# A change to a kernel

A Trainium2 kernel in raw Bass. Each change is traced through the code before it is run; then its result is given, and at the end why.

## The inputs

From the reference program:

~~~python
kernel_name = 'mk_dlrm_tower_d1_rec_r8_f150d3'
~~~

The reference program's inputs, by name, type and shape:

~~~text
dense_ctx: float32 [512, 16]
ids: int32 [512, 39]
tbl_0: float32 [12500, 16]
tbl_1: float32 [125000, 16]
tbl_2: float32 [1250, 16]
tbl_3: float32 [1000, 16]
tbl_4: float32 [1250, 16]
tbl_5: float32 [1000, 16]
tbl_6: float32 [12500, 16]
tbl_7: float32 [1250, 16]
tbl_8: float32 [1250, 16]
tbl_9: float32 [125000, 16]
tbl_10: float32 [1250, 16]
tbl_11: float32 [1000, 16]
tbl_12: float32 [125000, 16]
tbl_13: float32 [12500, 16]
tbl_14: float32 [125000, 16]
tbl_15: float32 [1250, 16]
tbl_16: float32 [125000, 16]
tbl_17: float32 [125000, 16]
tbl_18: float32 [1000, 16]
tbl_19: float32 [1000, 16]
tbl_20: float32 [125000, 16]
tbl_21: float32 [1000, 16]
tbl_22: float32 [1250, 16]
tbl_23: float32 [1250, 16]
tbl_24: float32 [125000, 16]
tbl_25: float32 [125000, 16]
tbl_26: float32 [1250, 16]
tbl_27: float32 [125000, 16]
tbl_28: float32 [1250, 16]
tbl_29: float32 [125000, 16]
tbl_30: float32 [1250, 16]
tbl_31: float32 [12500, 16]
tbl_32: float32 [12500, 16]
tbl_33: float32 [1250, 16]
tbl_34: float32 [1000, 16]
tbl_35: float32 [125000, 16]
tbl_36: float32 [1250, 16]
tbl_37: float32 [1250, 16]
tbl_38: float32 [12500, 16]
W_top1: float32 [272, 512]
b_top1: float32 [512]
W_top2: float32 [512, 256]
b_top2: float32 [256]
W_top3: float32 [256, 1]
L0_rec_W0: float32 [1521, 128]
L0_rec_W1: float32 [2496, 128]
L0_rec_W2: float32 [2496, 128]
L0_rec_b0: float32 [128]
L0_rec_b1: float32 [128]
L0_rec_b2: float32 [128]
~~~

## The kernel

This version passes the check below.

~~~python
from contextlib import ExitStack
import numpy as np
import concourse.bass as bass
from concourse import mybir
F32 = mybir.dt.float32
I32 = mybir.dt.int32
ALU = mybir.AluOpType
ACT = mybir.ActivationFunctionType
AX = mybir.AxisListType
B, F, D = 512, 39, 16
S = 128
G = S // 2
CB = 32
N = CB * D
CH = B // CB
FG = 128 // CB
NG = -(-F // FG)
LAST = (F - (NG - 1) * FG) * CB
WRAP_G = 5
XROWS = F + WRAP_G * FG
R = F // 2 + 1
P0 = 3 * F
T0 = -(-R // 3)
K0_LAST = (R - 3 * (T0 - 1)) * F
T1 = -(-F // 2)
K1_LAST = (F - 2 * (T1 - 1)) * G
T1_LO = T1 // 2
GT = 4
RING = 3
H1, H2 = 512, 256
ZD = 2 * S
DC = 16
TILES = [T0, T1, T1]
KLAST = [K0_LAST, K1_LAST, K1_LAST]
GROUPS = [-(-t // GT) for t in TILES]
PER_CHUNK = sum(GROUPS)
def first_group(layer, c):
    lead = GROUPS[0] + GROUPS[1] + GROUPS[0]
    if layer == 1:
        return c * PER_CHUNK + GROUPS[0]
    if layer == 2:
        if isinstance(c, int) and c == CH - 1:
            return CH * PER_CHUNK - GROUPS[2]
        return c * PER_CHUNK + lead
    if isinstance(c, int) and c == 0:
        return 0
    return c * PER_CHUNK + lead - PER_CHUNK - GROUPS[0]
def run_steps(eng, step):
    step(0, 0, 0)
    step(1, 0, 0)
    step(0, 1, 1)
    with eng.Fori(0, CH - 2, 2) as c0:
        for u in range(2):
            step(2, c0 + u, u)
            step(1, c0 + (u + 1), (u + 1) % 2)
            step(0, c0 + (u + 2), u)
    step(2, CH - 2, 0)
    step(1, CH - 1, 1)
    step(2, CH - 1, 1)
def group_slot(layer, par, gi):
    base = first_group(layer, par + 2)
    return (base + gi) % RING
assert PER_CHUNK % RING == 0 and CH % 2 == 0
def build(nc, tables, ids, offs, dense, w0a, w0b, w1, w2, wt1, wt2, cols, out):
    with ExitStack() as ctx:
        def sb(name, shape, dt=F32):
            return ctx.enter_context(nc.sbuf_tensor(name, shape, dt))
        def psum(name, shape):
            return ctx.enter_context(nc.psum_tensor(name, shape, F32))
        def sem(name):
            return ctx.enter_context(nc.semaphore(name))
        xt = nc.dram_tensor("xt_scratch", (CH, XROWS, N), F32, kind="Internal").ap()
        ids_sb = sb("ids_sb", [128, CH * NG], I32)
        offs_sb = sb("offs_sb", [128, NG], I32)
        idx_sb = sb("idx_sb", [128, 2, NG], I32)
        gath = sb("gath", [128, 2, NG, D])
        w0_sb = sb("w0_sb", [128, T0, S])
        w0b_sb = sb("w0b_sb", [128, T0, S])
        w1_sb = sb("w1_sb", [128, T1, S])
        w2_sb = sb("w2_sb", [128, T1, S])
        w_sb = [w0_sb, w1_sb, w2_sb]
        cols_sb = sb("cols_sb", [128, 3 + H1 // 128 + 2 * (H2 // 128)])
        bias = cols_sb[:, 0:3]
        bt1_sb = cols_sb[:, 3:3 + H1 // 128]
        bt2_sb = cols_sb[:, 3 + H1 // 128:3 + (H1 + H2) // 128]
        wt3_sb = cols_sb[:, 3 + (H1 + H2) // 128:3 + (H1 + 2 * H2) // 128]
        base = sb("base", [128, 2, N])
        rot = sb("rot", [128, 2, T0, N])
        xrep = sb("xrep", [128, 2, T1, N])
        z = sb("z", [128, RING, GT, N])
        h = sb("h", [128, 2, N])
        direct = sb("direct", [128, 3, N])
        zt = sb("zt", [128, 4, B])
        wt1_sb = sb("wt1_sb", [128, 4, H1])
        wt2_sb = sb("wt2_sb", [128, H1 // 128, H2])
        m1 = z[:, 0, 0:H1 // 128, :]
        m2 = z[:, 1, 0:H2 // 128, :]
        y_sb = sb("y_sb", [1, B])
        acc = [psum(f"acc{i}", [128, N]) for i in range(3)]
        pm = [psum(f"pm{i}", [128, B]) for i in range(H1 // 128)]
        s_ids = sem("s_ids")
        s_idx = sem("s_idx")
        s_w0 = sem("s_w0")
        s_w0zero = sem("s_w0zero")
        s_w0fold = sem("s_w0fold")
        s_w = [None, sem("s_w1"), sem("s_w2")]
        s_cols = sem("s_cols")
        s_wt = sem("s_wt")
        s_gathered = [sem(f"s_gathered{i}") for i in range(2)]
        s_stored = [sem(f"s_stored{i}") for i in range(2)]
        s_rot = [sem(f"s_rot{i}") for i in range(2)]
        s_xlo = [sem(f"s_xlo{i}") for i in range(2)]
        s_xhi = [sem(f"s_xhi{i}") for i in range(2)]
        s_zready = sem("s_zready")
        s_zused = sem("s_zused")
        s_hready = [None, sem("s_hready1"), sem("s_hready2")]
        s_evac = [sem(f"s_evac{i}") for i in range(3)]
        s_summed = [sem(f"s_summed{i}") for i in range(3)]
        s_m1 = sem("s_m1")
        s_m1r = sem("s_m1r")
        s_m2 = sem("s_m2")
        s_m2r = sem("s_m2r")
        s_y = sem("s_y")
        s_yc = sem("s_yc")
        s_out = sem("s_out")
        block = ctx.enter_context(nc.Block())
        @block.gpsimd
        def _(pool):
            pool.wait_ge(s_ids, 32)
            nc.gpsimd.memset(w0b_sb[0:64, 0, :], 0.0).then_inc(s_w0zero, 1)
            def gather(c, slot):
                nc.gpsimd.tensor_tensor(idx_sb[:, slot, :], ids_sb[:, bass.ds(c * NG, NG)], offs_sb[:, :],
                                        ALU.add).then_inc(s_idx, 1)
                pool.wait_ge(s_idx, c + 1)
                pool.nop(nofuse=True)
                for j in range(NG):
                    p = 128 if j < NG - 1 else LAST
                    nc.gpsimd.indirect_dma_start(
                        gath[0:p, slot, j, :], None, tables,
                        bass.IndirectOffsetOnAxis(ap=idx_sb[0:p, slot, j:j + 1], axis=0),
                    ).then_inc(s_gathered[slot], 16)
            gather(0, 0)
            gather(1, 1)
            with pool.Fori(1, CH // 2) as i:
                for u in range(2):
                    pool.wait_ge(s_stored[u], i * 48)
                    gather(i * 2 + u, u)
        @block.sync
        def _(sp):
            sp.dma_start(ids_sb[:, :], ids).then_inc(s_ids, 16)
            sp.dma_start(offs_sb[:, :], offs).then_inc(s_ids, 16)
            def store(c, slot, n):
                sp.wait_ge(s_gathered[slot], n * (16 * NG))
                g = gath[:, slot, :, :]
                m = (NG - 1) * FG
                sp.dma_start(xt[c, 0:m, :].rearrange("(j q) (b d) -> (q b) j d", q=FG, d=D),
                             g[:, 0:NG - 1, :]).then_inc(s_stored[slot], 16)
                sp.dma_start(xt[c, m:F, :].rearrange("q (b d) -> (q b) d", d=D),
                             g[0:LAST, NG - 1, :]).then_inc(s_stored[slot], 16)
                sp.dma_start(xt[c, F:XROWS, :].rearrange("(j q) (b d) -> (q b) j d", q=FG, d=D),
                             g[:, 0:WRAP_G, :]).then_inc(s_stored[slot], 16)
            def fields(c, first, dims):
                return bass.AP(tensor=xt.tensor, offset=c * (XROWS * N) + first * N,
                               ap=[[n * N, count] for n, count in dims] + [[1, N]])
            def load_rot(c, slot):
                for j in range(3):
                    nt = (R - j + 2) // 3
                    sp.dma_start(base[j * F:(j + 1) * F, slot, :], fields(c, 0, [[1, F]])).then_inc(s_rot[slot], 16)
                    sp.dma_start(rot[j * F:(j + 1) * F, slot, 0:nt, :],
                                 fields(c, j, [[1, F], [3, nt]])).then_inc(s_rot[slot], 16)
            def load_x(c, slot, lo):
                t0, t1 = (0, T1_LO) if lo else (T1_LO, T1)
                for half in range(2):
                    tn = t1 if half == 0 or t1 < T1 else (F // 2)
                    sp.dma_start(xrep[half * G:(half + 1) * G, slot, t0:tn, :],
                                 fields(c, 2 * t0 + half, [[0, G], [2, tn - t0]])
                                 ).then_inc((s_xlo if lo else s_xhi)[slot], 16)
            store(0, 0, 1)
            store(1, 1, 1)
            sp.dma_start(w0_sb[0:P0, 0:T0 - 1, :], w0a[0:P0 * (T0 - 1), :].rearrange("(t p) s -> p t s", p=P0)
                         ).then_inc(s_w0, 16)
            sp.dma_start(w0_sb[0:K0_LAST, T0 - 1, :], w0a[P0 * (T0 - 1):, :]).then_inc(s_w0, 16)
            sp.wait_ge(s_w0zero, 1)
            sp.dma_start(w0b_sb[F:P0, 0, :], w0b[0:2 * F, :]).then_inc(s_w0, 16)
            sp.dma_start(w0b_sb[0:P0, 1:T0 - 1, :],
                         w0b[2 * F:2 * F + P0 * (T0 - 2), :].rearrange("(t p) s -> p t s", p=P0)
                         ).then_inc(s_w0, 16)
            sp.dma_start(w0b_sb[0:K0_LAST, T0 - 1, :], w0b[2 * F + P0 * (T0 - 2):, :]).then_inc(s_w0, 16)
            for l, w in ((1, w1), (2, w2)):
                full = (T1 - 1) * 128
                sp.dma_start(w_sb[l][:, 0:T1 - 1, :], w[0:full, :].rearrange("(t p) s -> p t s", p=128)
                             ).then_inc(s_w[l], 16)
                sp.dma_start(w_sb[l][0:K1_LAST, T1 - 1, :], w[full:, :]).then_inc(s_w[l], 16)
                if l == 1:
                    sp.dma_start(cols_sb[:, :], cols).then_inc(s_cols, 16)
                    for u in range(2):
                        sp.wait_ge(s_stored[u], 48)
                        load_rot(u, u)
                        load_x(u, u, True)
                        load_x(u, u, False)
            sp.dma_start(wt1_sb[G:128, 0, :], wt1[0:G, :]).then_inc(s_wt, 16)
            sp.dma_start(wt1_sb[G:128, 1, :], wt1[G:2 * G, :]).then_inc(s_wt, 16)
            sp.dma_start(wt1_sb[:, 2, :], wt1[2 * G:ZD, :]).then_inc(s_wt, 16)
            sp.dma_start(wt1_sb[0:DC, 3, :], wt1[ZD:ZD + DC, :]).then_inc(s_wt, 16)
            sp.dma_start(zt[0:DC, 3, :], dense).then_inc(s_wt, 16)
            sp.dma_start(wt2_sb[:, :, :], wt2.rearrange("(k p) n -> p k n", p=128)).then_inc(s_wt, 16)
            with sp.Fori(1, CH // 2) as i:
                for u in range(2):
                    c = i * 2 + u
                    store(c, u, i + 1)
                    sp.wait_ge(s_stored[u], i * 48 + 48)
                    sp.wait_ge(s_zready, first_group(1, c - 2))
                    load_rot(c, u)
                    sp.wait_ge(s_zready, first_group(2, c - 2) + (T1_LO - 1) // GT + 1)
                    load_x(c, u, True)
                    sp.wait_ge(s_zready, first_group(2, c - 2) + GROUPS[2])
                    load_x(c, u, False)
            sp.wait_ge(s_yc, 1)
            sp.dma_start(out.rearrange("b o -> o b"), y_sb[:, :]).then_inc(s_out, 16)
            sp.wait_ge(s_out, 16)
        @block.vector
        def _(dve):
            dve.wait_ge(s_w0zero, 1)
            dve.wait_ge(s_w0, 80)
            nc.vector.tensor_tensor(w0_sb[0:P0, 0:T0 - 1, :], w0_sb[0:P0, 0:T0 - 1, :],
                                    w0b_sb[0:P0, 0:T0 - 1, :], ALU.add).then_inc(s_w0fold, 1)
            nc.vector.tensor_tensor(w0_sb[0:K0_LAST, T0 - 1, :], w0_sb[0:K0_LAST, T0 - 1, :],
                                    w0b_sb[0:K0_LAST, T0 - 1, :], ALU.add).then_inc(s_w0fold, 1)
            def sum_over_d(layer, c, n):
                p0 = 0 if layer == 2 else G
                dve.wait_ge(s_evac[layer], n)
                nc.vector.tensor_reduce(
                    zt[p0:128, layer, bass.ds(c * CB, CB)],
                    direct[p0:128, layer, :].rearrange("p (b d) -> p b d", d=D),
                    AX.X, ALU.add).then_inc(s_summed[layer], 1)
            def step(layer, c, par):
                first = first_group(layer, c)
                for gi in range(GROUPS[layer]):
                    n = first + gi
                    if not isinstance(n, int) or n >= RING:
                        dve.wait_ge(s_zused, n - (RING - 1))
                    if gi == 0:
                        if layer == 0:
                            dve.wait_ge(s_rot[par], rot_count(c, par))
                        else:
                            dve.wait_ge(s_hready[layer], c + 1)
                            if layer == 1:
                                dve.wait_ge(s_xlo[par], x_count(c, par))
                    if gi == T1_LO // GT and layer == 1:
                        dve.wait_ge(s_xhi[par], x_count(c, par))
                    slot = group_slot(layer, par, gi) if not isinstance(n, int) else n % RING
                    last = min(GT, TILES[layer] - gi * GT)
                    for k in range(last):
                        t = gi * GT + k
                        p = (P0 if layer == 0 else 128) if t < TILES[layer] - 1 else KLAST[layer]
                        if layer == 0:
                            a, b = rot[0:p, par, t, :], base[0:p, par, :]
                        else:
                            a, b = xrep[0:p, par, t, :], h[0:p, layer - 1, :]
                        ins = nc.vector.tensor_tensor(z[0:p, slot, k, :], a, b, ALU.mult)
                    ins.then_inc(s_zready, 1)
                    if layer == 2 and gi == 1:
                        sum_over_d(1, c, c + 1)
                    if layer == 1 and gi == 1:
                        sum_over_d(0, c, c + 1)
                    if layer == 1 and gi == GROUPS[1] - 1 and not (isinstance(c, int) and c == 0):
                        sum_over_d(2, c - 1, c)
            def x_count(c, par):
                return (c - par) * 16 + 32
            def rot_count(c, par):
                return (c - par) * (8 * 6) + 16 * 6
            run_steps(dve, step)
            sum_over_d(2, CH - 1, CH)
            dve.wait_ge(s_y, 1)
            nc.vector.tensor_copy(y_sb[:, :], acc[2][0:1, :]).then_inc(s_yc, 1)
        @block.tensor
        def _(pe):
            pe.wait_ge(s_w0fold, 2)
            def step(layer, c, par):
                first = first_group(layer, c)
                if isinstance(c, int) and c == 0 and layer > 0:
                    pe.wait_ge(s_w[layer], 32)
                if not (isinstance(c, int) and c == 0):
                    pe.wait_ge(s_evac[layer], c)
                for gi in range(GROUPS[layer]):
                    n = first + gi
                    pe.wait_ge(s_zready, n + 1)
                    if layer == 2 and gi == 0 and par == 0 and not isinstance(c, int):
                        pe.wait_ge(s_w[2], 32)
                    slot = group_slot(layer, par, gi) if not isinstance(n, int) else n % RING
                    for k in range(min(GT, TILES[layer] - gi * GT)):
                        t = gi * GT + k
                        p = (P0 if layer == 0 else 128) if t < TILES[layer] - 1 else KLAST[layer]
                        mm = nc.tensor.matmul(acc[layer][:, :], w_sb[layer][0:p, t, :], z[0:p, slot, k, :],
                                              start=(t == 0), stop=(t == TILES[layer] - 1))
                    mm.then_inc(s_zused, 1)
            run_steps(pe, step)
            pe.wait_ge(s_wt, 16 * 6)
            pe.wait_ge(s_cols, 16)
            pe.wait_ge(s_summed[0], CH)
            pe.wait_ge(s_summed[1], CH)
            for m in range(H1 // 128):
                ms = slice(m * 128, (m + 1) * 128)
                nc.tensor.matmul(pm[m][:, :], wt1_sb[0:DC, 3, ms], zt[0:DC, 3, :], start=True, stop=False)
                for k in range(2):
                    nc.tensor.matmul(pm[m][:, :], wt1_sb[G:128, k, ms], zt[G:128, k, :], start=False, stop=False)
            pe.wait_ge(s_summed[2], CH)
            for m in range(H1 // 128):
                nc.tensor.matmul(pm[m][:, :], wt1_sb[:, 2, m * 128:(m + 1) * 128], zt[:, 2, :],
                                 start=False, stop=True).then_inc(s_m1, 1)
            for k in range(H1 // 128):
                pe.wait_ge(s_m1r, k + 1)
                for m in range(H2 // 128):
                    mm = nc.tensor.matmul(acc[m][:, :], wt2_sb[:, k, m * 128:(m + 1) * 128], m1[:, k, :],
                                          start=(k == 0), stop=(k == H1 // 128 - 1))
                    if k == H1 // 128 - 1:
                        mm.then_inc(s_m2, 1)
            pe.wait_ge(s_evac[2], CH)
            for k in range(H2 // 128):
                pe.wait_ge(s_m2r, k + 1)
                mm = nc.tensor.matmul(acc[2][0:1, :], wt3_sb[:, k:k + 1], m2[:, k, :],
                                      start=(k == 0), stop=(k == H2 // 128 - 1))
            mm.then_inc(s_y, 1)
        @block.scalar
        def _(act):
            act.wait_ge(s_cols, 16)
            def step(layer, c, par):
                first = first_group(layer, c)
                act.wait_ge(s_zused, first + GROUPS[layer])
                if layer < 2:
                    nc.scalar.activation(h[0:G, layer, :], acc[layer][0:G, :], ACT.Relu,
                                         bias=bias[0:G, layer:layer + 1])
                    nc.scalar.activation(h[G:128, layer, :], acc[layer][0:G, :], ACT.Relu,
                                         bias=bias[0:G, layer:layer + 1]).then_inc(s_hready[layer + 1], 1)
                if not (isinstance(c, int) and c == 0):
                    act.wait_ge(s_summed[layer], c)
                p0 = 0 if layer == 2 else G
                nc.scalar.activation(direct[p0:128, layer, :], acc[layer][p0:128, :], ACT.Relu,
                                     bias=bias[p0:128, layer:layer + 1]).then_inc(s_evac[layer], 1)
            run_steps(act, step)
            for m in range(H1 // 128):
                act.wait_ge(s_m1, m + 1)
                nc.scalar.activation(m1[:, m, :], pm[m][:, :], ACT.Relu, bias=bt1_sb[:, m:m + 1]).then_inc(s_m1r, 1)
            for m in range(H2 // 128):
                act.wait_ge(s_m2, m + 1)
                nc.scalar.activation(m2[:, m, :], acc[m][:, :], ACT.Relu, bias=bt2_sb[:, m:m + 1]).then_inc(s_m2r, 1)
def kernel(**inputs):
    import concourse.bacc as bacc
    from concourse.bass_utils import run_bass_kernel_spmd
    tables = [np.asarray(inputs[f"tbl_{f}"]) for f in range(F)]
    starts = np.cumsum([0] + [t.shape[0] for t in tables[:-1]]).astype(np.int32)
    ids = np.zeros((NG * FG, B), np.int32)
    ids[0:F] = np.asarray(inputs["ids"]).T
    offs = np.zeros((NG * FG, B), np.int32)
    offs[0:F] = starts[:, None]
    def spread(a):
        return np.ascontiguousarray(a.reshape(NG, FG, CH, CB).transpose(1, 3, 2, 0).reshape(128, CH * NG))
    g = np.arange(F)
    w0 = np.asarray(inputs["L0_rec_W0"]).reshape(F, F, S)
    w0a = np.concatenate([w0[g, (g + r) % F] for r in range(R)])
    w0b = np.concatenate([w0[(g + r) % F, g] for r in range(1, R)])
    arrays = {
        "tables": np.concatenate(tables), "ids": spread(ids), "offs": spread(offs)[:, 0:NG].copy(),
        "dense": np.ascontiguousarray(np.asarray(inputs["dense_ctx"]).T),
        "w0a": w0a, "w0b": w0b,
        "w1": np.asarray(inputs["L0_rec_W1"]), "w2": np.asarray(inputs["L0_rec_W2"]),
        "wt1": np.asarray(inputs["W_top1"]), "wt2": np.asarray(inputs["W_top2"]),
        "cols": np.ascontiguousarray(np.concatenate(
            [np.asarray(inputs[n]).reshape(-1, 128) for n in
             ("L0_rec_b0", "L0_rec_b1", "L0_rec_b2", "b_top1", "b_top2", "W_top3")]).T),
    }
    nc = bacc.Bacc("TRN2", target_bir_lowering=False, num_devices=1)
    args = [nc.dram_tensor(n, a.shape, mybir.dt.from_np(a.dtype), kind="ExternalInput").ap() for n, a in arrays.items()]
    out = nc.dram_tensor("out", (B, 1), F32, kind="ExternalOutput").ap()
    build(nc, *args, out)
    return run_bass_kernel_spmd(nc, [arrays], core_ids=[0]).results[0]["out"]
~~~

## The check

Each version is built for the chip and then run in the instruction-level simulator with its race detector on. The run must end, and the outputs must be finite and agree with the reference within bounds. A version can fail by a data race, a semaphore race, a deadlock, NaN or inf, wrong values, a read of memory that it has not written, or a refusal by the build. The simulator fills memory that was never written with NaN and refuses most reads of bytes that still belong to an earlier tile. The race detector takes semaphore waits and drains, with what follows from them, as order. Queue order serves between TensorE's matmuls and transposes, except in the row-tile case below; on another engine it does not order a compute instruction's write after an earlier compute instruction's read, whatever the distance. It also counts as data races, when nothing orders them, two engines on one PSUM bank and 32-partition quadrant, reads included; two matmuls from different row tiles of one tiling mode into one bank and quadrant; and two Pool instructions in which different Q7 cores both read or both write the same 16 partitions, the cores being counted from each operand's start partition. A wait on an engine's compute instruction covers its earlier compute instructions. Most reads of SBUF or PSUM bytes last written under another tensor's name are refused, padding included.

## Change 1, to the kernel above

~~~diff
--- before.py
+++ after.py
@@ -3,6 +3,7 @@
 import concourse.bass as bass
 from concourse import mybir
 F32 = mybir.dt.float32
+F32R = mybir.dt.float32r
 I32 = mybir.dt.int32
 ALU = mybir.AluOpType
 ACT = mybir.ActivationFunctionType
@@ -24,27 +25,45 @@
 K0_LAST = (R - 3 * (T0 - 1)) * F
 T1 = -(-F // 2)
 K1_LAST = (F - 2 * (T1 - 1)) * G
-T1_LO = T1 // 2
-GT = 4
-RING = 3
+TH = T1 // 2
 H1, H2 = 512, 256
 ZD = 2 * S
 DC = 16
 TILES = [T0, T1, T1]
 KLAST = [K0_LAST, K1_LAST, K1_LAST]
-GROUPS = [-(-t // GT) for t in TILES]
-PER_CHUNK = sum(GROUPS)
-def first_group(layer, c):
-    lead = GROUPS[0] + GROUPS[1] + GROUPS[0]
+PLAN = [
+    [("S", 0, 3), ("N", 3, 4)],
+    [("S", 0, 3), ("N", 3, 4), ("S", 7, 3), ("N", 10, 4), ("S", 14, 3), ("N", 17, 3)],
+    [("N", 19, 1), ("N", 17, 2), ("S", 10, 3), ("N", 13, 4), ("S", 0, 3), ("N", 3, 4), ("N", 7, 3)],
+]
+PE_ORDER = [[1, 0], [1, 0, 3, 2, 5, 4], [0, 1, 3, 2, 5, 6, 4]]
+HALF_DONE = [None, 3, 4]
+NMAX, SMAX = 4, 3
+RING = {"N": 3, "S": 3}
+PER_LAYER = {k: [sum(g[0] == k for g in p) for p in PLAN] for k in "NS"}
+PER_CHUNK = {k: sum(v) for k, v in PER_LAYER.items()}
+S_TILES = SMAX * PER_CHUNK["S"]
+assert all(PER_CHUNK[k] % RING[k] == 0 for k in "NS") and CH % 2 == 0
+assert all(sorted(t for _, a, n in p for t in range(a, a + n)) == list(range(TILES[l])) for l, p in enumerate(PLAN))
+W_LOADS = sum(1 + (t + n == T1 and n > 1) for p in PLAN[1:] for _, t, n in p)
+def first_group(kind, layer, c):
+    n0, n1, n2 = PER_LAYER[kind]
+    each = PER_CHUNK[kind]
     if layer == 1:
-        return c * PER_CHUNK + GROUPS[0]
+        return c * each + n0
     if layer == 2:
-        if isinstance(c, int) and c == CH - 1:
-            return CH * PER_CHUNK - GROUPS[2]
-        return c * PER_CHUNK + lead
-    if isinstance(c, int) and c == 0:
-        return 0
-    return c * PER_CHUNK + lead - PER_CHUNK - GROUPS[0]
+        return CH * each - n2 if isinstance(c, int) and c == CH - 1 else c * each + 2 * n0 + n1
+    return 0 if isinstance(c, int) and c == 0 else c * each - n2
+def group_number(layer, c, i):
+    kind = PLAN[layer][i][0]
+    at = sum(g[0] == kind for g in PLAN[layer][:i])
+    number = first_group(kind, layer, c) + at
+    slot = (number if isinstance(number, int) else first_group(kind, layer, 2) + at) % RING[kind]
+    return number, slot
+def s_weight(layer, i):
+    return SMAX * (sum(PER_LAYER["S"][:layer]) + sum(g[0] == "S" for g in PLAN[layer][:i]))
+def n_weight(layer, i):
+    return sum(g[2] for g in PLAN[layer][:i] if g[0] == "N")
 def run_steps(eng, step):
     step(0, 0, 0)
     step(1, 0, 0)
@@ -57,10 +76,8 @@
     step(2, CH - 2, 0)
     step(1, CH - 1, 1)
     step(2, CH - 1, 1)
-def group_slot(layer, par, gi):
-    base = first_group(layer, par + 2)
-    return (base + gi) % RING
-assert PER_CHUNK % RING == 0 and CH % 2 == 0
+def is_chunk(c, k):
+    return isinstance(c, int) and c == k
 def build(nc, tables, ids, offs, dense, w0a, w0b, w1, w2, wt1, wt2, cols, out):
     with ExitStack() as ctx:
         def sb(name, shape, dt=F32):
@@ -74,45 +91,56 @@
         offs_sb = sb("offs_sb", [128, NG], I32)
         idx_sb = sb("idx_sb", [128, 2, NG], I32)
         gath = sb("gath", [128, 2, NG, D])
-        w0_sb = sb("w0_sb", [128, T0, S])
-        w0b_sb = sb("w0b_sb", [128, T0, S])
-        w1_sb = sb("w1_sb", [128, T1, S])
-        w2_sb = sb("w2_sb", [128, T1, S])
-        w_sb = [w0_sb, w1_sb, w2_sb]
+        wn_sb = [sb(f"wn{l}", [128, sum(g[2] for g in PLAN[l] if g[0] == "N"), S]) for l in range(3)]
+        wh_sb = sb("wh_sb", [128, S_TILES, S], F32R)
+        wl_sb = sb("wl_sb", [128, S_TILES, S], F32R)
         cols_sb = sb("cols_sb", [128, 3 + H1 // 128 + 2 * (H2 // 128)])
         bias = cols_sb[:, 0:3]
         bt1_sb = cols_sb[:, 3:3 + H1 // 128]
         bt2_sb = cols_sb[:, 3 + H1 // 128:3 + (H1 + H2) // 128]
         wt3_sb = cols_sb[:, 3 + (H1 + H2) // 128:3 + (H1 + 2 * H2) // 128]
-        base = sb("base", [128, 2, N])
-        rot = sb("rot", [128, 2, T0, N])
-        xrep = sb("xrep", [128, 2, T1, N])
-        z = sb("z", [128, RING, GT, N])
-        h = sb("h", [128, 2, N])
+        base = sb("base", [128, N])
+        rot = sb("rot", [128, T0, N])
+        xlo = sb("xlo", [128, 2, TH, N])
+        xhi = sb("xhi", [128, T1 - TH, N])
+        zn = sb("zn", [128, RING["N"], NMAX, N])
+        zs = sb("zs", [128, RING["S"], SMAX, N])
+        zh = sb("zh", [128, RING["S"], SMAX, N], F32R)
+        zl = sb("zl", [128, RING["S"], SMAX, N], F32R)
         direct = sb("direct", [128, 3, N])
         zt = sb("zt", [128, 4, B])
-        wt1_sb = sb("wt1_sb", [128, 4, H1])
-        wt2_sb = sb("wt2_sb", [128, H1 // 128, H2])
-        m1 = z[:, 0, 0:H1 // 128, :]
-        m2 = z[:, 1, 0:H2 // 128, :]
         y_sb = sb("y_sb", [1, B])
+        w0a_sb = zn[:, 0, :, :].rearrange("p a (b s) -> p (a b) s", s=S)
+        w0b_sb = zn[:, 1, :, :].rearrange("p a (b s) -> p (a b) s", s=S)
+        wst = zs[:, 0:2, :, :].rearrange("p r a (b s) -> p (r a b) s", s=S)
+        m1 = zn[:, 0, 0:H1 // 128, :]
+        m2 = zn[:, 1, 0:H2 // 128, :]
+        wt1_sb = rot[:, 0:4, :]
+        wt2_sb = rot[:, 4:6, :].rearrange("p a (b n) -> p (a b) n", n=H2)
         acc = [psum(f"acc{i}", [128, N]) for i in range(3)]
-        pm = [psum(f"pm{i}", [128, B]) for i in range(H1 // 128)]
+        h_ps = [psum(f"h{i}", [128, N]) for i in range(2)]
+        base_ps = psum("base_ps", [128, N])
+        pm = [psum(f"pm{i}", [128, B]) for i in range(2)] + h_ps
         s_ids = sem("s_ids")
         s_idx = sem("s_idx")
         s_w0 = sem("s_w0")
         s_w0zero = sem("s_w0zero")
-        s_w0fold = sem("s_w0fold")
-        s_w = [None, sem("s_w1"), sem("s_w2")]
+        s_fold = sem("s_fold")
+        s_w = sem("s_w")
+        s_wh = sem("s_wh")
+        s_wl = sem("s_wl")
         s_cols = sem("s_cols")
         s_wt = sem("s_wt")
         s_gathered = [sem(f"s_gathered{i}") for i in range(2)]
         s_stored = [sem(f"s_stored{i}") for i in range(2)]
-        s_rot = [sem(f"s_rot{i}") for i in range(2)]
+        s_rot = sem("s_rot")
+        s_base = sem("s_base")
         s_xlo = [sem(f"s_xlo{i}") for i in range(2)]
-        s_xhi = [sem(f"s_xhi{i}") for i in range(2)]
-        s_zready = sem("s_zready")
-        s_zused = sem("s_zused")
+        s_xhi = sem("s_xhi")
+        s_ready = {"N": sem("s_nready"), "S": sem("s_sready")}
+        s_used = {"N": sem("s_nused"), "S": sem("s_sused")}
+        s_hi = sem("s_hi")
+        s_lo = sem("s_lo")
         s_hready = [None, sem("s_hready1"), sem("s_hready2")]
         s_evac = [sem(f"s_evac{i}") for i in range(3)]
         s_summed = [sem(f"s_summed{i}") for i in range(3)]
@@ -123,28 +151,69 @@
         s_y = sem("s_y")
         s_yc = sem("s_yc")
         s_out = sem("s_out")
+        def done(eng, layer, c, groups):
+            kind = PLAN[layer][groups - 1][0]
+            k = sum(g[0] == kind for g in PLAN[layer][:groups])
+            eng.wait_ge(s_ready[kind], first_group(kind, layer, c) + k)
         block = ctx.enter_context(nc.Block())
         @block.gpsimd
         def _(pool):
+            nc.gpsimd.memset(w0b_sb[0:64, 0, :], 0.0).then_inc(s_w0zero, 1)
             pool.wait_ge(s_ids, 32)
-            nc.gpsimd.memset(w0b_sb[0:64, 0, :], 0.0).then_inc(s_w0zero, 1)
-            def gather(c, slot):
+            def index(c, slot):
                 nc.gpsimd.tensor_tensor(idx_sb[:, slot, :], ids_sb[:, bass.ds(c * NG, NG)], offs_sb[:, :],
                                         ALU.add).then_inc(s_idx, 1)
-                pool.wait_ge(s_idx, c + 1)
-                pool.nop(nofuse=True)
-                for j in range(NG):
+            def gather(slot, js):
+                for j in js:
                     p = 128 if j < NG - 1 else LAST
                     nc.gpsimd.indirect_dma_start(
                         gath[0:p, slot, j, :], None, tables,
                         bass.IndirectOffsetOnAxis(ap=idx_sb[0:p, slot, j:j + 1], axis=0),
                     ).then_inc(s_gathered[slot], 16)
-            gather(0, 0)
-            gather(1, 1)
-            with pool.Fori(1, CH // 2) as i:
+            def indexed(c):
+                pool.wait_ge(s_idx, c + 1)
+                pool.nop(nofuse=True)
+            def low(layer, c, i):
+                number, slot = group_number(layer, c, i)
+                tiles = PLAN[layer][i][2]
+                p = P0 if layer == 0 else 128
+                pool.wait_ge(s_hi, number + 1)
+                nc.gpsimd.tensor_tensor(zl[0:p, slot, 0:tiles, :], zs[0:p, slot, 0:tiles, :],
+                                        zh[0:p, slot, 0:tiles, :].bitcast(F32), ALU.subtract).then_inc(s_lo, 1)
+            def lows(layer, c):
+                for i, g in enumerate(PLAN[layer]):
+                    if g[0] == "S":
+                        low(layer, c, i)
+            def body(c, slot, stored):
+                work = [(l, d, i) for l, d in ((2, 0), (1, 1), (0, 2)) for i, g in enumerate(PLAN[l]) if g[0] == "S"]
+                per = -(-NG // (len(work) - 1))
+                for k, (l, d, i) in enumerate(work):
+                    low(l, c + d, i)
+                    if stored is not None:
+                        if k == 0:
+                            pool.wait_ge(s_stored[slot], stored)
+                            index(c + 3, slot)
+                            indexed(c + 3)
+                        gather(slot, range(k * per, min(NG, k * per + per)))
+            for c in range(2):
+                index(c, c)
+                indexed(c)
+                gather(c, range(NG))
+            pool.wait_ge(s_stored[0], 48)
+            index(2, 0)
+            indexed(2)
+            gather(0, range(NG))
+            lows(0, 0)
+            lows(1, 0)
+            lows(0, 1)
+            with pool.Fori(0, (CH - 4) // 2) as i:
                 for u in range(2):
-                    pool.wait_ge(s_stored[u], i * 48)
-                    gather(i * 2 + u, u)
+                    body(i * 2 + u, 1 - u, i * 48 + 48 * (u + 1))
+            body(CH - 4, 1, 48 * ((CH - 4) // 2 + 1))
+            body(CH - 3, 0, None)
+            lows(2, CH - 2)
+            lows(1, CH - 1)
+            lows(2, CH - 1)
         @block.sync
         def _(sp):
             sp.dma_start(ids_sb[:, :], ids).then_inc(s_ids, 16)
@@ -162,59 +231,51 @@
             def fields(c, first, dims):
                 return bass.AP(tensor=xt.tensor, offset=c * (XROWS * N) + first * N,
                                ap=[[n * N, count] for n, count in dims] + [[1, N]])
-            def load_rot(c, slot):
+            def load_rot(c):
                 for j in range(3):
                     nt = (R - j + 2) // 3
-                    sp.dma_start(base[j * F:(j + 1) * F, slot, :], fields(c, 0, [[1, F]])).then_inc(s_rot[slot], 16)
-                    sp.dma_start(rot[j * F:(j + 1) * F, slot, 0:nt, :],
-                                 fields(c, j, [[1, F], [3, nt]])).then_inc(s_rot[slot], 16)
-            def load_x(c, slot, lo):
-                t0, t1 = (0, T1_LO) if lo else (T1_LO, T1)
+                    sp.dma_start(base[j * F:(j + 1) * F, :], fields(c, 0, [[1, F]])).then_inc(s_rot, 16)
+                    sp.dma_start(rot[j * F:(j + 1) * F, 0:nt, :],
+                                 fields(c, j, [[1, F], [3, nt]])).then_inc(s_rot, 16)
+            def load_x(c, dst, t0, t1, s):
                 for half in range(2):
-                    tn = t1 if half == 0 or t1 < T1 else (F // 2)
-                    sp.dma_start(xrep[half * G:(half + 1) * G, slot, t0:tn, :],
-                                 fields(c, 2 * t0 + half, [[0, G], [2, tn - t0]])
-                                 ).then_inc((s_xlo if lo else s_xhi)[slot], 16)
+                    tn = t1 if half == 0 or t1 < T1 else F // 2
+                    sp.dma_start(dst[half * G:(half + 1) * G, 0:tn - t0, :],
+                                 fields(c, 2 * t0 + half, [[0, G], [2, tn - t0]])).then_inc(s, 16)
+            def load_lo(c, slot):
+                load_x(c, xlo[:, slot, :, :], 0, TH, s_xlo[slot])
+            def load_hi(c):
+                load_x(c, xhi[:, :, :], TH, T1, s_xhi)
             store(0, 0, 1)
+            sp.wait_ge(s_stored[0], 48)
+            load_rot(0)
+            load_lo(0, 0)
+            load_hi(0)
             store(1, 1, 1)
-            sp.dma_start(w0_sb[0:P0, 0:T0 - 1, :], w0a[0:P0 * (T0 - 1), :].rearrange("(t p) s -> p t s", p=P0)
-                         ).then_inc(s_w0, 16)
-            sp.dma_start(w0_sb[0:K0_LAST, T0 - 1, :], w0a[P0 * (T0 - 1):, :]).then_inc(s_w0, 16)
-            sp.wait_ge(s_w0zero, 1)
-            sp.dma_start(w0b_sb[F:P0, 0, :], w0b[0:2 * F, :]).then_inc(s_w0, 16)
-            sp.dma_start(w0b_sb[0:P0, 1:T0 - 1, :],
-                         w0b[2 * F:2 * F + P0 * (T0 - 2), :].rearrange("(t p) s -> p t s", p=P0)
-                         ).then_inc(s_w0, 16)
-            sp.dma_start(w0b_sb[0:K0_LAST, T0 - 1, :], w0b[2 * F + P0 * (T0 - 2):, :]).then_inc(s_w0, 16)
-            for l, w in ((1, w1), (2, w2)):
-                full = (T1 - 1) * 128
-                sp.dma_start(w_sb[l][:, 0:T1 - 1, :], w[0:full, :].rearrange("(t p) s -> p t s", p=128)
-                             ).then_inc(s_w[l], 16)
-                sp.dma_start(w_sb[l][0:K1_LAST, T1 - 1, :], w[full:, :]).then_inc(s_w[l], 16)
-                if l == 1:
-                    sp.dma_start(cols_sb[:, :], cols).then_inc(s_cols, 16)
-                    for u in range(2):
-                        sp.wait_ge(s_stored[u], 48)
-                        load_rot(u, u)
-                        load_x(u, u, True)
-                        load_x(u, u, False)
+            sp.wait_ge(s_stored[1], 48)
+            done(sp, 0, 0, len(PLAN[0]))
+            load_rot(1)
+            load_lo(1, 1)
+            with sp.Fori(1, CH // 2) as i:
+                for u in range(2):
+                    c = i * 2 + u
+                    store(c, u, i + 1)
+                    sp.wait_ge(s_stored[u], i * 48 + 48)
+                    done(sp, 0, c - 1, len(PLAN[0]))
+                    load_rot(c)
+                    done(sp, 2, c - 2, HALF_DONE[2])
+                    load_hi(c - 1)
+                    done(sp, 2, c - 2, len(PLAN[2]))
+                    load_lo(c, u)
+            done(sp, 2, CH - 2, HALF_DONE[2])
+            load_hi(CH - 1)
+            done(sp, 0, CH - 1, len(PLAN[0]))
             sp.dma_start(wt1_sb[G:128, 0, :], wt1[0:G, :]).then_inc(s_wt, 16)
             sp.dma_start(wt1_sb[G:128, 1, :], wt1[G:2 * G, :]).then_inc(s_wt, 16)
             sp.dma_start(wt1_sb[:, 2, :], wt1[2 * G:ZD, :]).then_inc(s_wt, 16)
             sp.dma_start(wt1_sb[0:DC, 3, :], wt1[ZD:ZD + DC, :]).then_inc(s_wt, 16)
             sp.dma_start(zt[0:DC, 3, :], dense).then_inc(s_wt, 16)
-            sp.dma_start(wt2_sb[:, :, :], wt2.rearrange("(k p) n -> p k n", p=128)).then_inc(s_wt, 16)
-            with sp.Fori(1, CH // 2) as i:
-                for u in range(2):
-                    c = i * 2 + u
-                    store(c, u, i + 1)
-                    sp.wait_ge(s_stored[u], i * 48 + 48)
-                    sp.wait_ge(s_zready, first_group(1, c - 2))
-                    load_rot(c, u)
-                    sp.wait_ge(s_zready, first_group(2, c - 2) + (T1_LO - 1) // GT + 1)
-                    load_x(c, u, True)
-                    sp.wait_ge(s_zready, first_group(2, c - 2) + GROUPS[2])
-                    load_x(c, u, False)
+            sp.dma_start(wt2_sb, wt2.rearrange("(k p) n -> p k n", p=128)).then_inc(s_wt, 16)
             sp.wait_ge(s_yc, 1)
             sp.dma_start(out.rearrange("b o -> o b"), y_sb[:, :]).then_inc(s_out, 16)
             sp.wait_ge(s_out, 16)
@@ -222,10 +283,21 @@
         def _(dve):
             dve.wait_ge(s_w0zero, 1)
             dve.wait_ge(s_w0, 80)
-            nc.vector.tensor_tensor(w0_sb[0:P0, 0:T0 - 1, :], w0_sb[0:P0, 0:T0 - 1, :],
-                                    w0b_sb[0:P0, 0:T0 - 1, :], ALU.add).then_inc(s_w0fold, 1)
-            nc.vector.tensor_tensor(w0_sb[0:K0_LAST, T0 - 1, :], w0_sb[0:K0_LAST, T0 - 1, :],
-                                    w0b_sb[0:K0_LAST, T0 - 1, :], ALU.add).then_inc(s_w0fold, 1)
+            for i, (kind, t0, n) in enumerate(PLAN[0]):
+                dst, at = (wn_sb[0], n_weight(0, i)) if kind == "N" else (wst, s_weight(0, i))
+                whole = n - (t0 + n == T0)
+                nc.vector.tensor_tensor(dst[0:P0, at:at + whole, :], w0a_sb[0:P0, t0:t0 + whole, :],
+                                        w0b_sb[0:P0, t0:t0 + whole, :], ALU.add).then_inc(s_fold, 1)
+                if t0 + n == T0:
+                    nc.vector.tensor_tensor(dst[0:K0_LAST, at + whole, :], w0a_sb[0:K0_LAST, T0 - 1, :],
+                                            w0b_sb[0:K0_LAST, T0 - 1, :], ALU.add).then_inc(s_fold, 1)
+            for l in range(3):
+                a, b = SMAX * sum(PER_LAYER["S"][:l]), SMAX * sum(PER_LAYER["S"][:l + 1])
+                p = P0 if l == 0 else 128
+                dve.wait_ge(s_wh, l + 1)
+                nc.vector.tensor_tensor(wl_sb[0:p, a:b, :], wst[0:p, a:b, :], wh_sb[0:p, a:b, :].bitcast(F32),
+                                        ALU.subtract).then_inc(s_wl, 1)
+            dve.wait_ge(s_wl, 3)
             def sum_over_d(layer, c, n):
                 p0 = 0 if layer == 2 else G
                 dve.wait_ge(s_evac[layer], n)
@@ -233,67 +305,80 @@
                     zt[p0:128, layer, bass.ds(c * CB, CB)],
                     direct[p0:128, layer, :].rearrange("p (b d) -> p b d", d=D),
                     AX.X, ALU.add).then_inc(s_summed[layer], 1)
+            def x_tiles(layer, par, p, t, n):
+                if layer == 0:
+                    return rot[0:p, t:t + n, :]
+                return xlo[0:p, par, t:t + n, :] if t < TH else xhi[0:p, t - TH:t - TH + n, :]
             def step(layer, c, par):
-                first = first_group(layer, c)
-                for gi in range(GROUPS[layer]):
-                    n = first + gi
-                    if not isinstance(n, int) or n >= RING:
-                        dve.wait_ge(s_zused, n - (RING - 1))
-                    if gi == 0:
-                        if layer == 0:
-                            dve.wait_ge(s_rot[par], rot_count(c, par))
-                        else:
-                            dve.wait_ge(s_hready[layer], c + 1)
-                            if layer == 1:
-                                dve.wait_ge(s_xlo[par], x_count(c, par))
-                    if gi == T1_LO // GT and layer == 1:
-                        dve.wait_ge(s_xhi[par], x_count(c, par))
-                    slot = group_slot(layer, par, gi) if not isinstance(n, int) else n % RING
-                    last = min(GT, TILES[layer] - gi * GT)
-                    for k in range(last):
-                        t = gi * GT + k
-                        p = (P0 if layer == 0 else 128) if t < TILES[layer] - 1 else KLAST[layer]
-                        if layer == 0:
-                            a, b = rot[0:p, par, t, :], base[0:p, par, :]
-                        else:
-                            a, b = xrep[0:p, par, t, :], h[0:p, layer - 1, :]
-                        ins = nc.vector.tensor_tensor(z[0:p, slot, k, :], a, b, ALU.mult)
-                    ins.then_inc(s_zready, 1)
-                    if layer == 2 and gi == 1:
+                for i, (kind, t0, n) in enumerate(PLAN[layer]):
+                    number, slot = group_number(layer, c, i)
+                    if not isinstance(number, int) or number >= RING[kind]:
+                        dve.wait_ge(s_used["N"] if kind == "N" else s_lo, number - (RING[kind] - 1))
+                    if i == 0 and layer == 0:
+                        dve.wait_ge(s_rot, c * 96 + 96)
+                        dve.wait_ge(s_base, c + 1)
+                    if i == 0 and layer > 0:
+                        dve.wait_ge(s_hready[layer], c + 1)
+                    if i == 0 and layer == 1:
+                        dve.wait_ge(s_xlo[par], (c - par) * 16 + 32)
+                    if i == HALF_DONE[1] and layer == 1:
+                        dve.wait_ge(s_xhi, c * 32 + 32)
+                    other = base_ps if layer == 0 else h_ps[layer - 1]
+                    p = P0 if layer == 0 else 128
+                    z = zn if kind == "N" else zs
+                    ragged = t0 + n == TILES[layer]
+                    if n > ragged:
+                        m = n - ragged
+                        ins = nc.vector.tensor_tensor(z[0:p, slot, 0:m, :], x_tiles(layer, par, p, t0, m),
+                                                      other[0:p, :].unsqueeze(1).broadcast_to([p, m, N]), ALU.mult)
+                    if ragged:
+                        k = KLAST[layer]
+                        ins = nc.vector.tensor_tensor(z[0:k, slot, n - 1, :], x_tiles(layer, par, k, t0 + n - 1, 1)[:, 0, :],
+                                                      other[0:k, :], ALU.mult)
+                    ins.then_inc(s_ready[kind], 1)
+                    if layer == 2 and i == 2:
                         sum_over_d(1, c, c + 1)
-                    if layer == 1 and gi == 1:
+                    if layer == 1 and i == 2:
                         sum_over_d(0, c, c + 1)
-                    if layer == 1 and gi == GROUPS[1] - 1 and not (isinstance(c, int) and c == 0):
-                        sum_over_d(2, c - 1, c)
-            def x_count(c, par):
-                return (c - par) * 16 + 32
-            def rot_count(c, par):
-                return (c - par) * (8 * 6) + 16 * 6
+                if layer == 0 and not isinstance(c, int):
+                    sum_over_d(2, c - 2, c - 1)
+                if layer == 2 and is_chunk(c, CH - 1):
+                    sum_over_d(2, c - 1, c)
             run_steps(dve, step)
             sum_over_d(2, CH - 1, CH)
             dve.wait_ge(s_y, 1)
             nc.vector.tensor_copy(y_sb[:, :], acc[2][0:1, :]).then_inc(s_yc, 1)
         @block.tensor
         def _(pe):
-            pe.wait_ge(s_w0fold, 2)
+            pe.wait_ge(s_fold, 1 + len(PLAN[0]))
+            pe.wait_ge(s_wl, 3)
             def step(layer, c, par):
-                first = first_group(layer, c)
-                if isinstance(c, int) and c == 0 and layer > 0:
-                    pe.wait_ge(s_w[layer], 32)
-                if not (isinstance(c, int) and c == 0):
+                if is_chunk(c, 0) and layer == 1:
+                    pe.wait_ge(s_w, W_LOADS * 16)
+                if layer < 2 and not is_chunk(c, 0):
                     pe.wait_ge(s_evac[layer], c)
-                for gi in range(GROUPS[layer]):
-                    n = first + gi
-                    pe.wait_ge(s_zready, n + 1)
-                    if layer == 2 and gi == 0 and par == 0 and not isinstance(c, int):
-                        pe.wait_ge(s_w[2], 32)
-                    slot = group_slot(layer, par, gi) if not isinstance(n, int) else n % RING
-                    for k in range(min(GT, TILES[layer] - gi * GT)):
-                        t = gi * GT + k
+                if layer == 0 and not isinstance(c, int):
+                    pe.wait_ge(s_evac[2], c - 1)
+                if layer == 2 and is_chunk(c, CH - 1):
+                    pe.wait_ge(s_evac[2], c)
+                out_ps = acc[layer][:, :]
+                for o, i in enumerate(PE_ORDER[layer]):
+                    kind, t0, n = PLAN[layer][i]
+                    number, slot = group_number(layer, c, i)
+                    pe.wait_ge(s_ready["N"] if kind == "N" else s_lo, number + 1)
+                    for k in range(n):
+                        t = t0 + k
                         p = (P0 if layer == 0 else 128) if t < TILES[layer] - 1 else KLAST[layer]
-                        mm = nc.tensor.matmul(acc[layer][:, :], w_sb[layer][0:p, t, :], z[0:p, slot, k, :],
-                                              start=(t == 0), stop=(t == TILES[layer] - 1))
-                    mm.then_inc(s_zused, 1)
+                        first, last = o == 0 and k == 0, o == len(PLAN[layer]) - 1 and k == n - 1
+                        if kind == "N":
+                            mm = nc.tensor.matmul(out_ps, wn_sb[layer][0:p, n_weight(layer, i) + k, :],
+                                                  zn[0:p, slot, k, :], start=first, stop=last)
+                        else:
+                            a = s_weight(layer, i) + k
+                            nc.tensor.matmul(out_ps, wl_sb[0:p, a, :], zh[0:p, slot, k, :], start=first, stop=False)
+                            nc.tensor.matmul(out_ps, wh_sb[0:p, a, :], zl[0:p, slot, k, :], start=False, stop=False)
+                            mm = nc.tensor.matmul(out_ps, wh_sb[0:p, a, :], zh[0:p, slot, k, :], start=False, stop=last)
+                    mm.then_inc(s_used[kind], 1)
             run_steps(pe, step)
             pe.wait_ge(s_wt, 16 * 6)
             pe.wait_ge(s_cols, 16)
@@ -323,20 +408,93 @@
             mm.then_inc(s_y, 1)
         @block.scalar
         def _(act):
+            act.dma_start(w0a_sb[0:P0, 0:T0 - 1, :], w0a[0:P0 * (T0 - 1), :].rearrange("(t p) s -> p t s", p=P0)
+                          ).then_inc(s_w0, 16)
+            act.dma_start(w0a_sb[0:K0_LAST, T0 - 1, :], w0a[P0 * (T0 - 1):, :]).then_inc(s_w0, 16)
+            act.dma_start(w0b_sb[F:P0, 0, :], w0b[0:2 * F, :]).then_inc(s_w0, 16)
+            act.dma_start(w0b_sb[0:P0, 1:T0 - 1, :],
+                          w0b[2 * F:2 * F + P0 * (T0 - 2), :].rearrange("(t p) s -> p t s", p=P0)
+                          ).then_inc(s_w0, 16)
+            act.dma_start(w0b_sb[0:K0_LAST, T0 - 1, :], w0b[2 * F + P0 * (T0 - 2):, :]).then_inc(s_w0, 16)
+            for l, w in ((1, w1), (2, w2)):
+                for i, (kind, t0, n) in enumerate(PLAN[l]):
+                    dst, at = (wn_sb[l], n_weight(l, i)) if kind == "N" else (wst, s_weight(l, i))
+                    whole = n - (t0 + n == T1)
+                    if whole:
+                        act.dma_start(dst[:, at:at + whole, :],
+                                      w[t0 * 128:(t0 + whole) * 128, :].rearrange("(t p) s -> p t s", p=128)
+                                      ).then_inc(s_w, 16)
+                    if whole < n:
+                        act.dma_start(dst[0:K1_LAST, at + whole, :], w[(T1 - 1) * 128:, :]).then_inc(s_w, 16)
+            act.dma_start(cols_sb[:, :], cols).then_inc(s_cols, 16)
+            for l in range(3):
+                a, b = SMAX * sum(PER_LAYER["S"][:l]), SMAX * sum(PER_LAYER["S"][:l + 1])
+                p = P0 if l == 0 else 128
+                if l == 0:
+                    act.wait_ge(s_fold, 1)
+                else:
+                    act.wait_ge(s_w, W_LOADS * 16)
+                nc.scalar.copy(wh_sb[0:p, a:b, :], wst[0:p, a:b, :]).then_inc(s_wh, 1)
             act.wait_ge(s_cols, 16)
-            def step(layer, c, par):
-                first = first_group(layer, c)
-                act.wait_ge(s_zused, first + GROUPS[layer])
+            def high(layer, c, groups):
+                p = P0 if layer == 0 else 128
+                for i in groups:
+                    if PLAN[layer][i][0] == "S":
+                        number, slot = group_number(layer, c, i)
+                        n = PLAN[layer][i][2]
+                        act.wait_ge(s_ready["S"], number + 1)
+                        if not isinstance(number, int) or number >= RING["S"]:
+                            act.wait_ge(s_used["S"], number - (RING["S"] - 1))
+                        nc.scalar.copy(zh[0:p, slot, 0:n, :], zs[0:p, slot, 0:n, :]).then_inc(s_hi, 1)
+            def copy_base(c):
+                act.wait_ge(s_rot, c * 96 + 96)
+                if not is_chunk(c, 0):
+                    done(act, 0, c - 1, len(PLAN[0]))
+                nc.scalar.copy(base_ps[0:P0, :], base[0:P0, :]).then_inc(s_base, 1)
+            def finish(layer, c):
+                for kind in "NS":
+                    act.wait_ge(s_used[kind], first_group(kind, layer, c) + PER_LAYER[kind][layer])
                 if layer < 2:
-                    nc.scalar.activation(h[0:G, layer, :], acc[layer][0:G, :], ACT.Relu,
+                    nc.scalar.activation(h_ps[layer][0:G, :], acc[layer][0:G, :], ACT.Relu,
                                          bias=bias[0:G, layer:layer + 1])
-                    nc.scalar.activation(h[G:128, layer, :], acc[layer][0:G, :], ACT.Relu,
+                    nc.scalar.activation(h_ps[layer][G:128, :], acc[layer][0:G, :], ACT.Relu,
                                          bias=bias[0:G, layer:layer + 1]).then_inc(s_hready[layer + 1], 1)
-                if not (isinstance(c, int) and c == 0):
-                    act.wait_ge(s_summed[layer], c)
+                    if not is_chunk(c, 0):
+                        act.wait_ge(s_summed[layer], c)
+                elif is_chunk(c, CH - 1):
+                    act.wait_ge(s_summed[2], c)
                 p0 = 0 if layer == 2 else G
                 nc.scalar.activation(direct[p0:128, layer, :], acc[layer][p0:128, :], ACT.Relu,
                                      bias=bias[p0:128, layer:layer + 1]).then_inc(s_evac[layer], 1)
+            def step(layer, c, par):
+                s_at = [i for i, g in enumerate(PLAN[layer]) if g[0] == "S"]
+                if layer == 0:
+                    if isinstance(c, int):
+                        copy_base(c)
+                    high(0, c, s_at)
+                    if not is_chunk(c, 0):
+                        finish(1, c - 1)
+                        if not isinstance(c, int):
+                            act.wait_ge(s_summed[2], c - 1)
+                elif layer == 1:
+                    if is_chunk(c, 0):
+                        finish(0, c)
+                        high(1, c, s_at)
+                    else:
+                        high(1, c, s_at[:1])
+                        finish(2, c - 1)
+                        if not is_chunk(c, CH - 1):
+                            copy_base(c + 1)
+                        high(1, c, s_at[1:])
+                else:
+                    if is_chunk(c, CH - 1):
+                        finish(1, c)
+                        high(2, c, s_at)
+                        finish(2, c)
+                    else:
+                        high(2, c, s_at[:1])
+                        finish(0, c + 1)
+                        high(2, c, s_at[1:])
             run_steps(act, step)
             for m in range(H1 // 128):
                 act.wait_ge(s_m1, m + 1)
~~~

### Trace

1. Diff in order.
 - Constants: PLAN splits tiles into "N" (plain fp32) and "S" (split into float32r high and low) groups; rings of 3 for each kind; new `first_group`, `group_number`, `s_weight`, `n_weight`.
 - Buffers: `wn`, `wh_sb`, `wl_sb`, single `base`/`rot`/`xhi`, double `xlo`, `zn`, `zs`, `zh`, `zl`; weight staging is aliased onto `zn`/`zs`, top weights onto `rot`.
 - PSUM: `h_ps` and `base_ps` added; `pm` is two new tensors plus `h_ps`.
 - Semaphores: `s_fold`, `s_w`, `s_wh`, `s_wl`, `s_base`, `s_ready`, `s_used`, `s_hi`, `s_lo`.
 - Pool: memset moved before the `s_ids` wait; low parts and gathers interleaved.
 - SP: weight loads removed, activation loads regrouped.
 - Vector: fold into `wn`/`wst`, low weights, whole-group multiplies from PSUM.
 - Tensor: three float32r matmuls per S tile; new group order.
 - Scalar: weight DMAs moved here, high copies, `copy_base`, `finish`.

2. Constants. F=39, R=20, P0=117, T0=7, K0_LAST=78, T1=20, K1_LAST=64, TH=10, CH=16, N=512. S groups per layer are 1, 3, 2, total 6; N groups are 1, 3, 5, total 9. Both are multiples of 3, so slots repeat per chunk. S_TILES=18, and `wst` offers 2·3·4=24 tiles.

3. Space, in bytes per partition. `wn` 14848, `wh`+`wl` 18432, `base` 2048, `rot` 14336, `xlo` 40960, `xhi` 20480, `zn` 24576, `zs`+`zh`+`zl` 55296, `direct` 6144, `zt` 8192, `y_sb` 2048, small tensors 640+40+80+1280+44=2084. The sum is 209444. The Trainium skill gives about 208 KiB usable, so about 3,300 bytes remain. PSUM holds 3 `acc`, 2 `h`, 1 `base_ps` and 2 `pm`, exactly 8 banks.

4. Startup staging. `w0b_sb` is `zn[:, 1, ...]`, viewed as 16 tiles of 128 columns. Pool writes `nc.gpsimd.memset(w0b_sb[0:64, 0, :], 0.0).then_inc(s_w0zero, 1)`: partitions 0 to 63 of tile 0. The rows 39 to 116 of the same tile are loaded by `act.dma_start(w0b_sb[F:P0, 0, :], w0b[0:2 * F, :])`. The overlap is partitions 39 to 63, 512 bytes each.
 Question: what orders the memset and that DMA? The old code had `sp.wait_ge(s_w0zero, 1)` directly before the DMA on its issuing engine; the diff removes it with the SP loads. The scalar block now opens with two `w0a` DMAs and then this one, with no wait before any of them.
 The remaining wait on the semaphore is `dve.wait_ge(s_w0zero, 1)`, on Vector, together with `dve.wait_ge(s_w0, 80)`. Those order the fold after both writers, not one writer against the other. Moving the memset to the front of Pool's stream only makes it early in time; the Trainium skill says the engines run in parallel and synchronize only through semaphores. Two unordered writes to the same bytes remain. If the memset landed second, weights for 25 rows would be zeroed.

5. Remaining staging. The fold writes `wst` tiles 0 to 2, then `s_fold` 1 lets Scalar copy `wh_sb`. `W_LOADS` is 7+7=14: six groups plus one ragged load for layer 1, seven groups for layer 2, where the one-tile group 19 needs a single DMA. The printed loop issues the same 14. Vector waits for `s_wh` 1, 2, 3, then `s_wl` 3, before its first write to `zs` or `zn`; that wait also covers its own fold reads. Tile-0 weight rows past 117 are neither copied nor read.

6. Activation loads. Layer 2's first four groups cover tiles 19, 17-18, 10-12, 13-16, all of `xhi`; HALF_DONE[2]=4 releases `load_hi`. Layer 1's first three groups cover 0 to 9, and `s_xhi` is awaited at i=3 with c·32+32. `load_rot(c)` waits until layer 0 of c-1 is multiplied, which follows `s_base` c, so Scalar has read `base`. These close.

7. Pool gathers. Body c=0 serves chunk 3 in slot 1 after stored count 48 (chunk 1 written out); c=1 serves chunk 4 in slot 0 after 96 (chunks 0 and 2). The last stored body is CH-4=12, chunk 15, slot 1, count 48·7=336, the seven earlier odd chunks. `indexed` keeps the `s_idx` wait. Layer 2, 1, 0 offer six S groups per body and per=2, so all ten gathers are issued by the fifth.

8. Ring reuse. Vector rewrites `zs` after `s_lo`, whose Pool instruction waited for `s_hi`, so both readers are done. Scalar rewrites `zh` after `s_used["S"]`; Pool's `zl` write follows through `s_hi`. PE reads after `s_lo`, which covers `zh` too. Closed.

9. PSUM and deadlock. `h_ps` is rewritten after `finish` sees the PE counts of that layer; the next layer's multiplies on the older values precede those in Vector order. `base_ps` is rewritten after `done(act, 0, c - 1, ...)`. `acc[2]` for c is started after `s_evac[2]` c, awaited in the earlier layer 0 step (c+1 there, minus 1). In the loop, Scalar's order is high of layer 2, `finish(0, c+1)`, high of layer 1, `finish(2)`, `copy_base`, then layer 0 and `finish(1)`; each waits on work queued earlier on Vector, Pool and PE. No cycle appears. Vector takes one PSUM input per multiply, and Pool operands are all in SBUF.

10. Weighing. The staging, rings, loads and PSUM handovers close. Step 4 does not: the memset and the Scalar-issued DMA write partitions 39 to 63 of one tile, with no wait between them on any schedule. It is met at the very start of the run, before any value is compared. The forecast is a data race report on `zn`.

Verdict before the run: it fails with a data race (chance of passing: 4 in 100).

### Result

The version failed with a data race.

~~~text
RaceCondition: Single-core race (core 0)
WRITE(zn) without proper synchronization with prior op WRITE(zn) which is Pool instruction #5, but this WRITE is only synchronized with Pool instructions through #4. The current op is SDMA packets on HWDGE queue of Activation (qActDynamicHW) engines 0,1,2,3,4,5,6,7,8,9,10,11,12 (#2 on engine 0).
Prior Instruction I-52 :  PL Memset out=[dt.float32@zn_set+2048:[[6144, 64], [1, 128]]] mode=Const constant=0  update:S[s_w0zero]++1
Current Instruction I-1446 : ACT DMACopy out=[dt.float32@zn_set+241664:[[6144, 78], [1, 128]]] in=[dt.float32@w0b_set:[[128, 78], [1, 128]]] queue=qActDynamicHW mode=Copy oob_is_err=True cce_op=AluOpType.bypass single_packet=False ant_dge_precooked=True  update:S[s_w0]+=16
~~~

## Trying a fix

Step 4 found this fault: Pool #5, I-52, is its memset, and I-1446 is Scalar's DMA of 78 rows, 39 to 116, into `zn`. Pool is covered only through #4. The repair must restore a `s_w0zero` wait on the DMA's new issuing engine.

~~~diff
--- before.py
+++ after.py
@@ -412,4 +412,5 @@
                           ).then_inc(s_w0, 16)
             act.dma_start(w0a_sb[0:K0_LAST, T0 - 1, :], w0a[P0 * (T0 - 1):, :]).then_inc(s_w0, 16)
+            act.wait_ge(s_w0zero, 1)
             act.dma_start(w0b_sb[F:P0, 0, :], w0b[0:2 * F, :]).then_inc(s_w0, 16)
             act.dma_start(w0b_sb[0:P0, 1:T0 - 1, :],
~~~

Scalar now issues the DMA only after the memset has completed, so rows 39 to 63 keep the loaded weights. The memset stands before Pool's first wait, so the new wait cannot deadlock; the total of 80 on `s_w0` and all space are unchanged. The other `w0b` loads miss the memset's bytes. The remaining risk is a later fault hidden behind this early one, such as a PSUM handover or a float32r build rule; steps 5 to 9 hold on a recount. Chance of passing: 87 in 100.

The patched version passed the check.

The pass confirms, in the simulator and not on a chip, that the added wait orders the two writes. The patch cures the fault; what it gives up is starting that load, and the DMAs queued after it, while the memset still runs. The try's "must" is too strong: a memset of rows 0 to 38 alone would leave the two writes no bytes in common (not run). The forecast's "steps 5 to 9 hold on a recount" is too wide: step 5 overlooks the fold's earlier write to `zs`, and step 9 overlooks SP's loads.

## Why change 1 failed

The deciding rule comes from the message: two writes to the same bytes, other than between TensorE's matmuls and transposes, need synchronization with each other. The Trainium skill's overview adds that engines synchronize only through semaphores. Before the change, `sp.wait_ge(s_w0zero, 1)` stood ahead of this load on SP, the engine that issued it. A chip could be harmed too: a late memset would zero 25 loaded rows of `w0b` (not run).

The trace in hindsight. The forecast before the first run was right, and step 4 decided it. Three side claims of the trace are false. Step 5 says Vector waits for `s_wl` 3 "before its first write to `zs` or `zn`"; the fold already writes `wst`, a view of `zs`, before those waits. They guard the first multiplies. Step 9 says of Scalar's steps that "each waits on work queued earlier on Vector, Pool and PE"; `copy_base` also has `act.wait_ge(s_rot, c * 96 + 96)`, met by SP's loads. Step 9 also places the wait before `acc[2]` for c in the earlier layer 0 step; for the last chunk it stands in that chunk's own layer 2 step, under `if layer == 2 and is_chunk(c, CH - 1)`, so the order still holds. The patched version's pass settles, in the simulator, the ring, PSUM and deadlock doubts.

To carry over. When a DMA moves to another issuing engine, list the waits that stood before it and check that the order each of them gave, where it is still needed, also holds on the new engine, above all where a memset fills part of the same destination; a reader's wait on both writers does not order the writers.
